# A change to a kernel

A Trainium2 kernel in Tile. Each change is traced through the code before it is run; then its result is given, and at the end why.

## The inputs

From the reference program:

~~~python
kernel_name = 'mk_conv_attn_hybrid_d2_conv_nhwc256_362c03'
~~~

The reference program's inputs, by name, type and shape:

~~~text
x: float32 [1, 64, 64, 256]
L0_conv_W1: float32 [256, 256, 1, 1]
L0_conv_W3: float32 [256, 256, 3, 3]
L0_conv_W5: float32 [256, 256, 5, 5]
L0_conv_Wdw: float32 [768, 1, 3, 3]
L0_conv_Wproj: float32 [256, 256, 1, 1]
L0_conv_temperature: float32 [8, 1, 1]
L1_attn_in_proj_w: float32 [2, 1024, 256]
L1_attn_conv_w: float32 [2, 512, 4]
L1_attn_conv_b: float32 [2, 512]
L1_attn_x_proj_w: float32 [2, 48, 512]
L1_attn_dt_proj_w: float32 [2, 512, 16]
L1_attn_dt_proj_b: float32 [2, 512]
L1_attn_A_log: float32 [2, 512, 16]
L1_attn_Dp: float32 [2, 512]
L1_attn_out_proj_w: float32 [2, 256, 512]
L1_attn_ln_g: float32 [256]
L1_attn_ln_b: float32 [256]
L1_attn_w1: float32 [512, 256]
L1_attn_b1: float32 [512]
L1_attn_w2: float32 [256, 512]
L1_attn_b2: float32 [256]
L1_ffn_Wr: float32 [256, 8]
L1_ffn_br: float32 [8]
L1_ffn_W1: float32 [8, 256, 512]
L1_ffn_b1: float32 [8, 512]
L1_ffn_W2: float32 [8, 512, 256]
L1_ffn_b2: float32 [8, 256]
L1_ffn_gamma: float32 [256]
L1_ffn_beta: float32 [256]
~~~

## The kernel

This version passes the check below. Parts that the changes do not touch are left out, as marked.

~~~python
from contextlib import ExitStack
import concourse.bass as bass
import concourse.tile as tile
from concourse import mybir
from concourse._compat import with_exitstack
from concourse.masks import make_identity
FP = mybir.dt.float32
BF = mybir.dt.bfloat16
I32 = mybir.dt.int32
U32 = mybir.dt.uint32
AF = mybir.ActivationFunctionType
ALU = mybir.AluOpType
# ... lines 13 to 17 left out
NT = H * W
# ... lines 19 to 21 left out
NCH = NT // N
# ... lines 23 to 28 left out
ET = DI // P
# ... lines 30 to 35 left out
ORDERED = {getattr(mybir.EngineType, e) for e in ("PE", "Activation", "DVE", "Pool", "SP")}
# ... lines 37 to 74 left out
def layer_norm(cx, pool, new_psum, src, dst, mul=None, rest=0, centred=False):
# ... lines 76 to 86 left out
    yield "PE"
# ... lines 88 to 97 left out
    for at in range(1 + rest):
# ... lines 99 to 103 left out
    for at in range(1 + rest):
# ... lines 105 to 132 left out
def conv_phase(cx, xT, w1, w3, w5, temp, qd, kd, vd, uk, uv):
# ... lines 134 to 137 left out
    with ExitStack() as ctx:
# ... lines 139 to 160 left out
        edges = {k: one.tile([P, 9, 6, TX], FP, name=f"edge{i}") for i, k in enumerate((0, 1, "q"))}
# ... lines 162 to 335 left out
        at = {"load": 0, "job": 0, "used": 0}
# ... lines 337 to 384 left out
        def transform_out(kind, pad, r0):
# ... lines 386 to 398 left out
            for n, fs in enumerate(f):
# ... lines 400 to 440 left out
        def norm_sums():
# ... lines 442 to 447 left out
            for j, (a, _, _, _) in enumerate(chunks):
# ... lines 449 to 452 left out
        def norm_inverse(chunks, ps):
# ... lines 454 to 459 left out
            for j, (_, kind, t, _) in enumerate(chunks):
# ... lines 461 to 493 left out
        with tc.manual_schedule(engines=ORDERED):
# ... lines 495 to 498 left out
            stats = one.tile([P, CT, NCH, 6], FP, name="stats")
            for t in range(CT):
                for c in range(NCH):
# ... lines 502 to 572 left out
            for n, (kind, half, t) in enumerate(units):
# ... lines 574 to 662 left out
class Group:
    def __init__(self, c, t, oT):
        self.c, self.t, self.oT = c, t, oT
        self.last = (c, t) == (NCH - 1, CT - 1)
def attention_phase(cx, early, xT, wproj, qd, kd, vd, x1d, ud):
    nc, tc = cx.nc, cx.tc
    with ExitStack() as ctx:
# ... lines 670 to 695 left out
        def project(c, oT):
# ... lines 697 to 711 left out
            if c == NCH - 1:
# ... lines 713 to 770 left out
        for c in range(NCH):
            q_t = q_next
            if c + 1 < NCH:
                q_next = load_q(c + 1)
            oT = op.tile([P, CT, N], FP, name="oT", tag="oT")
            for t in range(CT):
                g, sums = Group(c, t, oT), None
                for kb in range(NB):
# ... lines 779 to 806 left out
                    if (c, t, kb) == (NCH - 2, 1, 12):
# ... lines 808 to 812 left out
        for task in queue + [project(NCH - 1, oT)]:
            drain(task)
def general_attention_phase(cx, xT, wproj, over, qs, qd, kd, vd, md, x1d, ud):
# ... lines 816 to 822 left out
    with ExitStack() as ctx:
# ... lines 824 to 859 left out
        def maxima(p):
# ... lines 861 to 870 left out
            for b in range(NB):
                if b % 4 == 0 and b // 4 + 1 < NCH:
                    load_q(b // 4 + 1)
                part = sm.tile([P, 2, NCH], FP, name="part", tag="part")
                for kc in range(NCH):
# ... lines 876 to 882 left out
                    if kc == NCH - 1:
# ... lines 884 to 923 left out
        for p in range(4):
# ... lines 925 to 928 left out
            for c in range(NCH):
                if c + 1 < NCH:
# ... lines 931 to 964 left out
def mamba_phase(cx, early, w_in, w_x, w_out, w1, w2, x1d, ud, bcd, dtd, x2d, u2d, usum):
    nc, tc = cx.nc, cx.tc
    with ExitStack() as ctx:
        one = ctx.enter_context(tc.tile_pool(name="c_one", bufs=1))
        pr = ctx.enter_context(tc.tile_pool(name="c_pr", bufs=2))
        sp = ctx.enter_context(tc.tile_pool(name="c_sp", bufs=1))
        bcp = ctx.enter_context(tc.tile_pool(name="c_bc", bufs=5))
        dtp = ctx.enter_context(tc.tile_pool(name="c_dt", bufs=3))
        up = ctx.enter_context(tc.tile_pool(name="c_u", bufs=3))
        hp = ctx.enter_context(tc.tile_pool(name="c_h", bufs=4))
        ip = ctx.enter_context(tc.tile_pool(name="c_i", bufs=2))
        tl = ctx.enter_context(tc.tile_pool(name="c_tl", bufs=1))
        pda = ctx.enter_context(tc.tile_pool(name="c_pda", bufs=2, space=PSUM))
        py = ctx.enter_context(tc.tile_pool(name="c_py", bufs=1, space=PSUM))
        pmm = ctx.enter_context(tc.tile_pool(name="c_pmm", bufs=2, space=PSUM))
        ptl = ctx.enter_context(tc.tile_pool(name="c_ptl", bufs=1, space=PSUM))
        win, wx, wout, aneg, halo, state, taps = [], [], [], [], [], [], []
        halos = one.tile([P, 2, ET, 3], FP, name="halos")
        nc.gpsimd.memset(halos, 0.0)
        odd = one.tile([P, 2], FP, name="odd")
        nc.vector.tensor_reduce(odd, cx.ident.rearrange("p (a b) -> p b a", b=2), AX.X, ALU.add)
        nc.vector.tensor_scalar(odd[:, 1:2], odd[:, 1:2], 1e33, None, ALU.mult)
        nc.vector.memset(odd[:, 0:1], 0.0)
        for d in range(2):
            for lst, have, src, shape, nm in (
                (win, early.win, w_in, [P, CT, 2 * DI], "win"), (wx, early.wx, w_x, [P, ET, DR + 2 * DS], "wx"),
                (wout, None, w_out, [P, ET, C], "wout"),
            ):
                if d == 0 and have is not None:
                    lst.append(have)
                    continue
                t_ = one.tile(shape, FP, name=f"{nm}{d}")
                nc.sync.dma_start(out=t_, in_=src[d])
                lst.append(t_)
            aneg.append(one.tile([P, ET * DS], FP, name=f"aneg{d}"))
            halo.append(halos[:, d])
            st = one.tile([P, DI // 32, SQ], FP, name=f"state{d}")
            nc.vector.memset(st, 0.0)
            state.append(st)
            if d == 0:
                taps.append(early.taps)
                continue
            tp = one.tile([P, ET * 4, P], FP, name=f"taps{d}")
            diagonals(cx, tp, d)
            taps.append(tp)
        wdt = early.wdt
        w1s = one.tile([P, CT, 2 * C], FP, name="w1s")
        nc.sync.dma_start(out=w1s, in_=w1)
        w2s = one.tile([P, FT, C], FP, name="w2s")
        nc.sync.dma_start(out=w2s, in_=w2)
        skip = [one.tile([P, ET, P], FP, name=f"skip{d}") for d in range(2)]
        for d in range(2):
            for e in range(ET):
                nc.vector.tensor_scalar(
                    skip[d][:, e, :].rearrange("q (j p) -> q j p", j=4), cx.ident.rearrange("q (p j) -> q j p", j=4),
                    cx.col(f"dp{d}", e), None, ALU.mult,
                )
        b1c = one.tile([P, FT], FP, name="b1c")
        nc.vector.tensor_scalar(b1c, cx.col("b1", 0, FT), 0.01, None, ALU.mult)
        def mm_psum():
            return pmm.tile([P, N], FP, name="mm", tag="mm")
        def tl_psum():
            return ptl.tile([P, N], FP, name="tl", tag="tl")
        def in_proj(d, u, e):
            ps = mm_psum()
            for t in range(CT):
                nc.tensor.matmul(
                    ps, win[d][:, t, P * e : P * e + P], u[:, t, ::-1] if d else u[:, t, :],
                    start=t == 0, stop=t == CT - 1,
                )
            return ps
        def load_u(i):
            c, d = divmod(i, 2)
            u = early.new_u()
            nc.sync.dma_start(out=u, in_=ud[NCH - 1 - c if d else c])
            gots[i] = {"u": u}
        def in_pair(q, e):
            return [in_proj(q % 2, gots[q]["u"], e), in_proj(q % 2, gots[q]["u"], e + 1)]
        def few():
            return sp.tile([P, N], FP, name="few", tag="few", bufs=3)
        def prepare(q):
# ... lines 1046 to 1056 stand in the diff
            nc.scalar.copy(halo[d], xp[:, :, N : N + 3])
            for _ in range(4):
                yield
            xc = None
            for e in range(ET + 1):
                if e > 0:
                    xc = got["xc"] = xc or pr.tile([P, ET, N], FP, name="xc", tag="xc")
                    nc.scalar.activation(xc[:, e - 1, :], ps, AF.Identity, bias=cx.col(f"convb{d}", e - 1))
                if e < ET:
                    ps = mm_psum()
                    for k in range(4):
                        nc.tensor.matmul(
                            ps, taps[d][:, 4 * e + k, :], xp[:, e, k : k + N], start=k == 0, stop=k == 3
                        )
                yield
            nc.scalar.activation(xc, xc, AF.Silu)
            yield
            ps = mm_psum()
            nx = DR + 2 * DS
            for e in range(ET):
                nc.tensor.matmul(ps[0:nx, :], wx[d][:, e, :], xc[:, e, :], start=e == 0, stop=e == ET - 1)
            yield
            xd = few()[0:nx, :]
            nc.scalar.copy(xd, ps[0:nx, :])
            at = 0 if d else DR
            nc.sync.dma_start(out=bcd[q], in_=xd[at : at + 2 * DS, :])
            yield
            r = slice(32 * d, 32 * d + DR)
            ex = dt = None
            for e in range(ET + 1):
                if e > 0:
                    ex = early.wide("ex")[:, :, 0:N] if e == 1 else ex
                    dt = dt or sp.tile([P, ET, N], FP, name="dt", tag="dt")
                    nc.scalar.activation(ex[:, e - 1, :], ps, AF.Abs, bias=cx.col(f"dtb{d}", e - 1))
                    nc.scalar.activation(dt[:, e - 1, :], ps, AF.Relu, bias=cx.col(f"dtb{d}", e - 1))
                if e < ET:
                    ps = mm_psum()
                    nc.tensor.matmul(ps, wdt[r, P * e : P * e + P], xd[r, :], start=True, stop=True)
                yield
            nc.scalar.activation(ex, ex, AF.Exp, scale=-1.0)
            yield
            rds, sums = {}, {}
            for e in range(ET + 2):
                if e < ET:
                    rd = rds[e] = few()
                    nc.scalar.activation(rd, ex[:, e, :], AF.Identity, scale=-1.0, bias=-1.0)
                    nc.scalar.add(rd, rd, 1.0)
                if e > 1:
                    nc.scalar.copy(dt[:, e - 2, :], sums.pop(e - 2))
                if 0 < e <= ET:
                    ps = sums[e - 1] = mm_psum()
                    for v, x in enumerate((rds.pop(e - 1), ex[:, e - 1, :], dt[:, e - 1, :])):
# ... lines 1109 to 1129 stand in the diff
            if v == 0:
                eng.tensor_tensor(dt[:, e, :], dt[:, e, :], ex[:, e, :], ALU.add)
                if q < 2:
                    return
                if e == 0:
                    firsts[q] = ip.tile([P, ET], FP, name="first", tag="first", bufs=1)
                nc.gpsimd.tensor_tensor(firsts[q][:, e : e + 1], dt[:, e, 0:1], odd[:, 0:1], ALU.add)
                if e % 2:
                    first_rows[q, e // 2] = cx.rows.tile([P, 2], FP, name="first_row", tag="first_row", bufs=2)
                    nc.sync.dma_start(out=first_rows[q, e // 2], in_=firsts[q][:, e - 1 : e + 1])
            else:
                x = few()
                eng.tensor_tensor(x, dt[:, e, :], xc[:, e, :], ALU.mult)
                eng.tensor_tensor(dt[:, e, 0:1], dt[:, e, 0:1], odd[:, 1:2], ALU.add)
                for w, piece in enumerate((dt[:, e, :], x)):
                    nc.sync.dma_start(out=dtd[2 * q + w][e].rearrange("p j n -> (p j) n"), in_=piece)
        def load_first(q, h):
            t_ = got_first[q, h] = ip.tile([P, 4, 2], FP, name="first_r", tag="first_r", bufs=1)
            rows = first_rows.pop((q, h)).rearrange("(c j) e -> c (j e)", j=4)
            nc.sync.dma_start(out=t_.rearrange("p j e -> p (j e)"), in_=rows[:, None].to_broadcast([32, 4, 8]))
        def carry(q, h, part):
            tiles = slice(2 * h, 2 * h + 2)
            if part == 0:
                x = brought[q, h] = ip.tile([P, 2, 2, SQ], FP, name="brought", tag="in")
                first = got_first.pop((q, h)).rearrange("p (a b) e -> p e a b", b=2)[:, :, :, 1]
                a = aneg[q % 2].rearrange("p (e a b k) -> p e a b k", e=ET, a=2, b=2)[:, tiles, :, 1, :]
                nc.gpsimd.tensor_tensor(x, a, first[..., None].to_broadcast([P, 2, 2, SQ]), ALU.mult)
            elif part == 1:
                nc.scalar.activation(brought[q, h], brought[q, h], AF.Exp)
            else:
                old = state[q % 2].rearrange("p (e a b) k -> p e a b k", a=2, b=2)[:, tiles, :, 1, :]
                nc.gpsimd.tensor_tensor(brought[q, h], brought[q, h], old, ALU.mult)
        def load_bc(i, k):
            tiles = []
            for nm, r in (("b", 0), ("c", DS)):
                t_ = bcp.tile([P, N], FP, name=nm, tag=nm)
                rows = bcd[i][r : r + DS, :].rearrange("(s k) n -> k s n", s=4)[k]
                nc.sync.dma_start(out=t_, in_=rows[None].to_broadcast([32, 4, N]))
                tiles.append(t_)
            bcs[i, k] = tiles
        def load_dt(i, e, j):
            tiles = []
            for v, nm in enumerate(("dtr", "dtxr")):
                t_ = dtp.tile([P, 2, N], FP, name=nm, tag=nm)
                rows = dtd[2 * i + v][e, :, j : j + 2, :].rearrange("p j n -> p (j n)")
                nc.sync.dma_start(
                    out=t_.rearrange("p j n -> p (j n)"), in_=rows[:, None].to_broadcast([32, 4, 2 * N])
                )
                tiles.append(t_)
            dts[i, e, j] = tiles
        def output(i):
            c, d = divmod(i, 2)
            g = gots[i]["xc"]
            if d == 0:
                m_of[c] = tl.tile([P, CT, N], FP, name="m", tag="m", bufs=2)
            for co in range(CT):
                ps = mm_psum()
                for f in range(ET):
                    nc.tensor.matmul(
                        ps, wout[d][:, f, P * co : P * co + P], g[:, f, :], start=f == 0, stop=f == ET - 1
                    )
                yield
                if d == 0:
                    nc.scalar.copy(m_of[c][:, co, :], ps)
                else:
                    nc.vector.tensor_tensor(m_of[c][:, co, :], m_of[c][:, co, :], ps, ALU.add)
            yield
        def tail(c):
            m = m_of[c]
            hn = tl.tile([P, CT, N], FP, name="hn", tag="hn")
            yield from layer_norm(cx, tl, tl_psum, m, hn, nc.gpsimd, 2)
            x1 = tl.tile([P, CT, N], FP, name="x1", tag="ln_xc")
            nc.sync.dma_start(out=x1, in_=x1d[c])
            for t in range(CT):
                nc.scalar.activation(
                    hn[:, t, :], hn[:, t, :], AF.Identity, scale=cx.col("lng", t), bias=cx.col("lnb", t)
                )
            yield "DMA"
            yield "POOL"
            nc.gpsimd.tensor_tensor(m, x1, m, ALU.add)
            yield "PE"
# ... lines 1211 to 1213 left out
            for f in range(FT):
# ... lines 1215 to 1220 left out
                yield "PE"
                nc.vector.scalar_tensor_tensor(a, ps, cx.col("b1", f), a, ALU.add, ALU.max)
            x2 = m
            for co in range(CT):
# ... lines 1225 to 1230 left out
                yield "PE"
# ... lines 1232 to 1240 left out
        def start():
            got, xp = gots[0], early.xp
            x1 = tl.tile([P, CT, N], FP, name="x1", tag="a1b")
            nc.gpsimd.dma_start(out=x1, in_=x1d[NCH - 1])
# ... lines 1245 to 1298 left out
            zs = in_pair(0, ET)
# ... lines 1300 to 1305 left out
            for h in range(2):
                z = sp.tile([P, 2, N], FP, name="z", tag="z", bufs=3)
                got.setdefault("z", []).append(z)
                for f in range(2):
                    nc.scalar.copy(z[:, f, :], zs[f])
                if h == 0:
                    zs = in_pair(0, ET + 2)
# ... lines 1313 to 1316 left out
            nc.sync.dma_start(out=ud[NCH - 1], in_=un)
# ... lines 1318 to 1326 left out
            load_u(1)
# ... lines 1328 to 1330 left out
        def last_output():
            g, m = gots[2 * NCH - 1]["xc"], m_of[NCH - 1]
# ... lines 1333 to 1365 left out
                halves.append(a)
            for f in range(FT):
                for co in range(CT):
                    nc.tensor.matmul(
                        ps[co], w2s[:, f, P * co : P * co + P], halves[f // 2][:, f % 2, :], start=False, stop=f == FT - 1
                    )
            nc.scalar.activation(m[:, 0, :], ps[0], AF.Identity, bias=cx.col("b2", 0))
            nc.vector.tensor_scalar(m[:, 1, :], ps[1], cx.col("b2", 1), None, ALU.add)
            nc.sync.dma_start(out=x2d[c], in_=m)
            u2 = tl.tile([P, CT, N], FP, name="u2", tag="hn")
            fast_norm(cx, tl, tl_psum, m, u2)
            nc.sync.dma_start(out=u2d[c], in_=u2)
            nc.vector.tensor_reduce(usum[:, :, c : c + 1], u2, AX.X, ALU.add)
        halves = []
        slots = [
            (i, e, k, j) for i in range(2 * NCH) for e in range(ET) for k in range(SQ) for j in (0, 2)
        ]
        SPS = ET * SQ * 2
        firsts, first_rows, got_first, brought = {}, {}, {}, {}
        gots, bcs, dts, m_of, das, us, ys, hs = {}, {}, {}, {}, {}, {}, {}, {}
        def decay(n):
            if n >= len(slots):
                return
            i, e, k, j = slots[n]
            da = das[n] = pda.tile([P, 2, N], FP, name="da", tag="da")
            for v in range(2):
                a = SQ * (4 * e + j + v) + k
                nc.scalar.activation(
                    da[:, v, :], dts[i, e, j][0][:, v, :], AF.Exp, scale=aneg[i % 2][:, a : a + 1]
                )
        def inflow(n):
            if n >= len(slots):
                return
            i, e, k, j = slots[n]
            u = us[n] = up.tile([P, 2, N], FP, name="dbx", tag="dbx")
            nc.gpsimd.tensor_tensor(
                u, dts[i, e, j][1], bcs[i, k][0][:, None, :].to_broadcast([P, 2, N]), ALU.mult
            )
        def recur(n):
            i, e, k, j = slots[n]
            da, u = das[n], us.pop(n)
            h = hs[n] = hp.tile([P, 2, N], FP, name="h", tag="h")
            if n % SPS in POOLED:
                das[n] = h
            nc.vector.tensor_tensor_scan(
                das[n].rearrange("p v n -> p (v n)"), da.rearrange("p v n -> p (v n)"),
                u.rearrange("p v n -> p (v n)"), state[i % 2][:, 4 * e + j, k : k + 1], ALU.mult, ALU.add,
            )
            if n % SPS not in POOLED:
                nc.vector.tensor_tensor(h, da, bcs[i, k][1][:, None, :].to_broadcast([P, 2, N]), ALU.mult)
        def pooled(n):
            i, e, k, j = slots[n]
            nc.gpsimd.tensor_tensor(hs[n], hs[n], bcs[i, k][1][:, None, :].to_broadcast([P, 2, N]), ALU.mult)
        def bring(n):
            if n >= len(slots) or n in there:
                return
            there.add(n)
            i, e, k, j = slots[n]
            if i < 2:
                return
            nc.scalar.activation(
                us[n][:, 1, 0:1], us[n][:, 1, 0:1], AF.Identity, bias=brought[i, e // 2][:, e % 2, j // 2, k : k + 1]
            )
        def keep(n):
            i, e, k, j = slots[n]
            g = 4 * e + j
            nc.scalar.copy(state[i % 2][:, g : g + 2, k], das.pop(n)[:, :, N - 1])
        def sum_states(n):
            i, e, k, _ = slots[n]
            if k == 0:
                ys[i, e] = py.tile([P, N], FP, name="y", tag="y")
                nc.tensor.matmul(ys[i, e], skip[i % 2][:, e, :], gots[i]["xc"][:, e, :], start=True, stop=False)
            for j in range(4):
                nc.tensor.matmul(
                    ys[i, e][32 * j : 32 * j + 32, :], cx.sel, hs[n + j // 2][:, j % 2, :],
                    start=False, stop=k == SQ - 1,
                )
            del hs[n], hs[n + 1]
        def close(i, e):
            g, z = gots[i]["xc"], gots[i]["z"]
# ... lines 1446 to 1456 stand in the diff
            "DMA": {},
        }
        needs = ["PE"]
        with tc.manual_schedule(engines=ORDERED):
            gots[0] = {"u": early.u}
            begin = start()
            step(begin)
            coming = prepare(1)
            tails, prep, out, ending = [], None, None, None
            for n, (i, e, k, j) in enumerate(slots):
                at = n % SPS
                if at == 0:
                    prep, coming = coming, None
                if at in CARRY and 1 < i + (at > 16) < 2 * NCH:
                    carry(i + (at > 16), *CARRY[at])
                inflow(n + 2)
                if n > 0:
                    keep(n - 1)
                if n > 0:
                    decay(n + 1)
                bring(n + 1)
                if at == 8:
                    bring(n + 2)
                recur(n)
                nxt = (i, e + 1) if e < ET - 1 else (i + 1, 0)
                if nxt[0] < 2 * NCH:
                    if e == ET - 1 and j == 0:
                        load_bc(i + 1, k)
                    if (k, j) == (1, 2):
                        load_dt(*nxt, 0)
                    if (k, j) == (2, 2):
                        load_dt(*nxt, 2)
                if n > 0 and (n - 1) % SPS in POOLED:
                    pooled(n - 1)
                if j == 2 and n > 2 and (n - 3) % SPS in POOLED:
                    sum_states(n - 3)
                if j == 0 and n > 0:
                    if (n - 2) % SPS not in POOLED:
                        sum_states(n - 2)
                    if k == 0:
                        close(*slots[n - 2][:2])
                        if e == 0:
                            out = output(i - 1)
                if 1 <= at <= 3 and out is not None:
                    step(out)
                    if at == 3:
                        out = None
                        if (i - 1) % 2:
                            tails.append(tail((i - 1) // 2))
                if at == 0 and i > 0:
                    for z in gots[i]["z"]:
                        nc.scalar.activation(z, z, AF.Silu)
                if i == 0:
                    step(begin)
                step(prep, LATE.get(at, 1) if i == 0 else 1)
                if at >= SPS - AHEAD and i + 2 < 2 * NCH:
                    coming = coming or prepare(i + 2)
                    step(coming)
                if i > 0 and at in (2, 4):
                    dt_piece(i, 1, 2 if at == 2 else 3)
                if at == 1 and i > 1:
                    load_first(i, 1)
                elif at in (10, 30) and 1 < i + (at > 16) < 2 * NCH:
                    carry(i + (at > 16), at < 16, 1)
                if i == 2 * NCH - 1 and at in (26, 28):
                    ending = ending or last_output()
                    step(ending)
                if tails and (i == 2 * NCH - 1 or at not in FULL[needs[0]]):
                    needs[0] = next(tails[0], None)
                    if needs[0] is None:
                        tails.pop(0)
                        needs[0] = "PE"
            sum_states(len(slots) - 2)
            close(2 * NCH - 1, ET - 1)
            for t in tails:
                drain(t)
            drain(ending)
            last_tail(NCH - 1)
def expert_phase(cx, experts, x2d, u2d, usum, outT):
    nc, tc = cx.nc, cx.tc
    with ExitStack() as ctx:
# ... lines 1538 to 1600 left out
        for k in range(2):
            ew = one.tile([P, EXPERT_ROW], FP, name=f"ew{k}")
            for h, r in enumerate((rowf, rowg)):
# ... lines 1604 to 1636 left out
        def finish(c, r, x):
            o = io.tile([P, CT, N], FP, name="o", tag="o")
            new = lambda: pln.tile([P, N], FP, name="ln", tag="ln")
            if c < NCH - 1:
# ... lines 1641 to 1651 left out
        for c in range(NCH):
# ... lines 1653 to 1682 left out
):
# ... lines 1684 to 1688 left out
    usum = const.tile([P, CT, NCH], FP, name="usum")
# ... lines 1690 to 1695 left out
    x1d = scratch(NCH, [P, CT, N], "x1d")
    ud = scratch(NCH, [P, CT, N], "ud")
    bcd, dtd = scratch(2 * NCH, [2 * DS, N], "bcd"), scratch(4 * NCH, [ET, 32, 4, N], "dtd")
    x2d = scratch(NCH, [P, CT, N], "x2d")
    u2d = scratch(NCH, [P, CT, N], "u2d")
# ... lines 1701 to 1703 left out
    x1g, ug, x2g, u2g, bcg, dtg = (
        scratch(NCH, [P, CT, N], "x1g"), scratch(NCH, [P, CT, N], "ug"), scratch(NCH, [P, CT, N], "x2g"),
        scratch(NCH, [P, CT, N], "u2g"), scratch(2 * NCH, [2 * DS, N], "bcg"),
        scratch(4 * NCH, [ET, 32, 4, N], "dtg"),
# ... lines 1708 to 1806 left out
~~~

## The check

Each version is built for the chip and then run in the instruction-level simulator with its race detector on. The run must end, and the outputs must be finite and agree with the reference within bounds. A version can fail by a data race, a semaphore race, a deadlock, NaN or inf, wrong values, a read of memory that it has not written, or a refusal by the build. The simulator fills memory that was never written with NaN and refuses most reads of bytes that still belong to an earlier tile. Tile gives a tile its slot at its first write; tiles of one tag take their slots in the order in which the code first writes them, while other ready work may be reordered; a deadlock over slots is found when the kernel is built.

## Change 1, to the kernel above

~~~diff
--- before.py
+++ after.py
@@ -1046,11 +1046,13 @@
             d, got = q % 2, gots[q]
             ps = in_pair(q, 0)
             yield
+            yield
             xp = early.wide("xp")
             nc.scalar.copy(xp[:, :, 0:3], halo[d])
             for v in range(2):
                 nc.scalar.copy(xp[:, v, 3:], ps[v])
             ps = in_pair(q, 2)
+            yield
             yield
             for v in range(2):
                 nc.scalar.copy(xp[:, 2 + v, 3:], ps[v])
@@ -1109,21 +1111,22 @@
                         nc.tensor.matmul(ps, cx.ident, x, start=v == 0, stop=v == 2)
                 yield
             nc.scalar.activation(ex, ex, AF.Ln, bias=1.0)
+            zs = in_pair(q, ET)
             yield
             got["dt"] = dt
-            for at, (v, e) in enumerate(((0, 0), (1, 0), (0, 1), (1, 1), (0, 2), (0, 3))):
+            for at, (v, e) in enumerate(((0, 0), (1, 0), (0, 1), (0, 2), (0, 3), (1, 1))):
                 dt_piece(q, v, e, ex)
                 if at == 4 and q > 1:
                     load_first(q, 0)
-                if at in (1, 3):
-                    zs = in_pair(q, ET + at - 1)
-                if at in (2, 4):
+                if at == 1:
+                    zs = in_pair(q, ET + 2)
+                    if q + 1 < 2 * NCH:
+                        load_u(q + 1)
+                if at in (0, 2):
                     z = sp.tile([P, 2, N], FP, name="z", tag="z", bufs=3)
                     got.setdefault("z", []).append(z)
                     for f in range(2):
                         nc.scalar.copy(z[:, f, :], zs[f])
-                if at == 3 and q + 1 < 2 * NCH:
-                    load_u(q + 1)
                 yield
         def dt_piece(q, v, e, ex=None, eng=nc.gpsimd):
             dt, xc = gots[q]["dt"], gots[q]["xc"]
@@ -1446,11 +1449,11 @@
             nc.vector.tensor_tensor(g[:, e, :], ys.pop((i, e)), z[e // 2][:, e % 2, :], ALU.mult)
         there = set()
         CARRY = {30: (0, 0), 31: (0, 2), 9: (1, 0), 11: (1, 2)}
-        POOLED = {4, 10, 12, 18, 20, 28}
-        AHEAD = 3
+        POOLED = {4, 10, 12, 18, 28}
+        AHEAD = 5
         LATE = {0: 0, 1: 0, 2: 0, 3: 0, 4: 0, 7: 5, 13: 2, 14: 2, 15: 2, 16: 2}
         FULL = {
-            "PE": {0, 1, 2, 3, 4, 5, 6, 7, 9, 18, 19, 20, 21, 25, 27, 29, 30},
+            "PE": {0, 1, 2, 3, 4, 5, 6, 7, 9, 18, 19, 20, 21, 23, 25, 27, 29},
             "ACT": {0, 6, 7, 8, 16, 17, 18, 19, 20, 21, 22, 23, 30, 31},
             "POOL": {0, 1, 2, 4, 24, 25, 26, 27, 28, 29, 30, 31},
             "DVE": {8, 16},
~~~

### Trace

**Step 1. The hunks, in order.**
- `prepare` gains two bare `yield`s: one before `xp = early.wide("xp")`, one after `in_pair(q, 2)`. They touch tag "mm" (2 PSUM slots) and the wide tile.
- The first `zs = in_pair(q, ET)` moves into the `Ln` segment. The piece order becomes (0,0),(1,0),(0,1),(0,2),(0,3),(1,1). The second `zs` and `load_u(q + 1)` go to piece 1, and the z copies to pieces 0 and 2.
- `POOLED` loses 20.
- `AHEAD` goes from 3 to 5.
- `FULL["PE"]` gains 23 and loses 30. `LATE` is a context line and keeps its old values.

**Step 2. Sizes.** Two z tiles of two blocks each, and pieces up to e = 3, give ET = 4. State rows are indexed `4 * e + j`, and `CARRY` keys reach 31. With SPS = `ET * SQ * 2`, SQ = 4 and SPS = 32. So at = 8e + 2k + j/2.

**Step 3. Segments of `prepare`, old and new.**
- Old: 1 in_pair; 2 xp; 3-6 copies and the four yields; 7-11 conv; 12 Silu; 13 x matmul; 14 xd; 15-19 dt; 20 Exp; 21-26 sums; 27 Ln; 28-33 pieces.
- New: 1 in_pair; 2 empty; 3 xp; 4 empty; 5-8 copies and yields; 9-13 conv; 14 Silu; 15; 16 xd; 17-21 dt; 22 Exp; 23-28 sums; 29 Ln plus zs; 30-35 pieces.

The totals are 33 and 35.

**Step 4. Steady state, i ≥ 1.** `at >= SPS - AHEAD` now begins at 27, so segments 1-5 run at 27..31 of the previous unit and segment s ≥ 6 runs at at = s - 6. Ln is at 23 and the pieces are at 24..29. Previously s ran at s - 4, with Ln at 23 and the pieces at 24..29. The later work keeps its places, which is what raising AHEAD by two is for.

**Step 5. Do the two "mm" slots deadlock in steady state?** The zs pair is written at 23 and copied at 24. The second is written at 25 and copied at 26. The next unit's in_pair(…, 0) is at 27, with copies at 29. Its second pair is at 29, with copies at 31. Before the last unit no other "mm" user falls in 27..31, and `output` steps at 1..3. The sums are all popped by segment 28, before the zs of segment 29. Every pair is drained by ScalarE before TensorE asks for slots again, so this closes.

**Step 6. `load_u` and the wide tile in steady state.** `load_u(q + 1)` at 25 sets `gots[q + 1]` before the coming generator first runs at 27. The last read of `ex`, piece (0,3), is at 28, and the next xp write is at 29. Both orders hold.

**Step 7. Unit i = 0.** Here `coming = prepare(1)` has had no steps ahead, and `step(prep, LATE.get(at, 1) if i == 0 else 1)` sets the pace. The helper's body is left out; the second argument reads as a step count. The values are 0 for 0..4, 1 at 5 and 6, 5 at 7, 1 for 8..12, 2 for 13..16, and 1 for 17..31. The sum is 2 + 5 + 5 + 8 + 15 = 35, so segment 35 is just reached, at 31.

By hand: at 5 seg 1; 6 seg 2; 7 segs 3-7; 8-12 segs 8-12; 13 segs 13, 14; 14 segs 15, 16; 15 segs 17, 18; 16 segs 19, 20; 17 seg 21; then s = at + 4. The pieces, 30..35, fall at 26..31. Before the change the pieces, 28..33, fell at 24..29. So in unit 0 alone every piece is two slots later than before.

**Step 8. Does any reader in unit 0 outrun the late pieces?** Piece index 1 is (v, e) = (1, 0), segment 31, at at = 27. It issues `nc.sync.dma_start(out=dtd[2 * q + w][e].rearrange("p j n -> (p j) n"), in_=piece)` for q = 1, e = 0, which writes `dtd[2][0]` and `dtd[3][0]`.

The reader is `if (k, j) == (1, 2): load_dt(*nxt, 0)`. With e = 3, k = 1, j = 2, at = 24 + 2 + 1 = 27 and nxt = (1, 0). It reads `dtd[2 * i + v][e, :, j : j + 2, :]`, that is `dtd[2][0]` and `dtd[3][0]`.

Both fall at n = 27. In the loop body the load block stands above `step(prep, ...)`, so the read is written first and the store second. Dependencies follow the order of the code: the load has no earlier writer to wait for, and the later store can only wait for the load. Before the change the store was segment 29 at at = 25, two slots ahead of the load.

**Step 9. Could someone else have written those bytes?** `dtd` comes from `scratch(4 * NCH, [ET, 32, 4, N], "dtd")`. The only printed writer is `dt_piece` with v = 1, and rows 2 and 3 belong to q = 1. Unit 0 writes rows 0 and 1. The general path has its own `dtg`. Nothing printed fills rows 2 and 3 before n = 27.

The loaded tiles feed `inflow(32)` at n = 30 (`dts[i, e, j][1]`) and `decay(32)` at n = 31 (`dts[i, e, j][0]`), so the bytes are used.

**Step 10. The other loads of unit 1.** `load_dt(1, 0, 2)` at 29 follows the store. `load_dt(1, 1, 0)` is at n = 35, after piece (1,1) at 31. `load_bc(1, 0)` at 24 follows segment 16 at 14. Only the first load is uncovered.

**Step 11. Does unit 0 deadlock at build, before the run?** At 27 TensorE gets the zs pair for unit 1 and then in_pair(2, 0), which needs those two slots. They are freed by the z copies at 28. Ahead of these on ScalarE stand `keep(27)` and `decay(29)`, which need only DVE scans already fed. `recur(28)` takes the h slot of 24, summed at 26. TensorE therefore resumes.

If xp and ex share one wide slot (the allocator is left out), the xp write of unit 2 at 29 waits for the GpSimd add of piece (0,3) at 30. Before that add come `inflow(31)`, `pooled(28)`, and `inflow(32)`, which needs `recur(29)`; `decay(29)` was issued at 28. None needs the blocked ScalarE copy, so there is no cycle. `load_u(2)` at 27 also precedes the coming generator's first step in the same slot.

**Step 12. `POOLED` without 20.** At n = 20 the scan writes PSUM `da`, and VectorE multiplies into h with one PSUM input, which the Trainium skill's PSUM page allows. `sum_states(20)` moves from n = 23 to n = 22, after `recur(21)`. That closes.

**Step 13. Weighing.** The certain fault is the load at n = 27 of `dtd[2][0]` and `dtd[3][0]`, two slots' shift having put their first store just behind it. It holds on every schedule. The forecast is a read of DRAM that was never written. If it is not refused as such, the same bytes arrive as NaN in unit 1's decay and inflow. No build-time cycle was found ahead of it.

Verdict before the run: it reads memory that it has not written, or goes out of bounds (chance of passing: 4 in 100).

### Result

The version produced NaN or inf.

~~~text
NonfiniteError: dtd2_120 has 131072 nan elements, 100%
~~~

## Trying a fix

Step 8 found it: `dtd2_120` is likely `dtd[2]`, read at n = 27 before its first store, hence 100% NaN over ET * 32 * 4 * N = 131072 elements. `LATE` must supply two further steps, one each at 6 and 7, for the two added yields.

~~~diff
--- before.py
+++ after.py
@@ -1452,5 +1452,5 @@
         POOLED = {4, 10, 12, 18, 28}
         AHEAD = 5
-        LATE = {0: 0, 1: 0, 2: 0, 3: 0, 4: 0, 7: 5, 13: 2, 14: 2, 15: 2, 16: 2}
+        LATE = {0: 0, 1: 0, 2: 0, 3: 0, 4: 0, 6: 2, 7: 6, 13: 2, 14: 2, 15: 2, 16: 2}
         FULL = {
             "PE": {0, 1, 2, 3, 4, 5, 6, 7, 9, 18, 19, 20, 21, 23, 25, 27, 29},
~~~

Unit 0 runs segments 2 and 3 at 6, 4 to 9 at 7, and the pieces at 24 to 29. Piece (1, 0) stores `dtd[2][0]` and `dtd[3][0]` at 25, ahead of the load at 27. The total of 37 steps leaves two after the end, as 35 did for 33 segments. The remaining risk is a slot cycle in left-out code around the moved `zs`; it looks small, since the copies keep the old slots. Chance of passing: 90 in 100.

The patched version passed the check.

The pass bears out the order as the cause, and the patch keeps every hunk of the change; the patched version was not run on a chip, and no hunk was tested alone. "must supply two" is too strong: one further step puts the store at 26. "= 131072" needs N = 256; N is left out, and `b // 4 + 1 < NCH` suggests 512, where the load's `[32, 4, 2 * N]` fits. "keep the old slots" fails for z: 26, 28 became 24, 26.

## Why change 1 failed

Dependencies follow the order of the code: a load written above the first store of its bytes has no writer to wait for. The rule comes from the language's tracking; the order itself is visible in the code. Before the change, the store at 25 preceded the load by two slots. On a chip the load would read whatever the scratch held, so the fault is real there too and can give wrong values (not run).

The trace in hindsight. Steps 7 to 9 decided it.

Step 7 is false in "every piece is two slots later than before": (1,1) goes from 27 to 31, four later, and (0,2) and (0,3) go from 28 to 29 and 29 to 30, one later. (0,0), (1,0) and (0,1) are two later.

The result settles step 13's open "If it is not refused as such": the bytes were met as NaN, likely at the load itself, ahead of unit 1's decay and inflow. It also shows that the program was built, so step 11's finding of no build deadlock held. Step 11's one-slot wide tile rested on left-out lines; in the patched version that add is at 28, before the xp write at 29.

To carry over. When yields are added to a generator whose first use is paced by its own step table, recount that table for the first unit and set each DRAM store against the load that reads it, including their order within one slot.
